# A change to a kernel

A Trainium2 kernel in raw Bass. Each change is traced through the code before it is run; then its result is given, and at the end why.

## The inputs

The reference program's inputs, by name, type and shape:

~~~text
x: float32 [384, 1024]
src: int32 [12672]
dst: int32 [12672]
edge_type_5: int32 [12672]
L0_gnn_edge_type_weights: float32 [4]
L0_gnn_wq: float32 [1024, 1024]
L0_gnn_bq: float32 [1024]
L0_gnn_wk: float32 [1024, 1024]
L0_gnn_bk: float32 [1024]
L0_gnn_wv: float32 [1024, 1024]
L0_gnn_bv: float32 [1024]
L0_gnn_wiq: float32 [1024, 1024]
L0_gnn_biq: float32 [1024]
L0_gnn_wik: float32 [1024, 1024]
L0_gnn_bik: float32 [1024]
L0_gnn_wiv: float32 [1024, 1024]
L0_gnn_biv: float32 [1024]
L0_gnn_wo: float32 [1024, 1024]
L0_gnn_bo: float32 [1024]
L0_ffn_W1: float32 [4096, 1024]
L0_ffn_b1: float32 [4096]
L0_ffn_W2: float32 [1024, 4096]
L0_ffn_b2: float32 [1024]
~~~

## The kernel

This version passes the check below. Parts that the changes do not touch are left out, as marked.

~~~python
import itertools
from contextlib import ExitStack
import concourse.bass as bass
from concourse import mybir
F32 = mybir.dt.float32
F32R = mybir.dt.float32r
BF16 = mybir.dt.bfloat16
F16 = mybir.dt.float16
I32 = mybir.dt.int32
ALU = mybir.AluOpType
ACT = mybir.ActivationFunctionType
AX = mybir.AxisListType
P = 128
N = 384
NT = N // P
D = 1024
KO = D // P
HD = 64
PAIRS = D // (2 * HD)
F = 4 * D
FT = F // P
E = 12672
CH = E // P
CPI = 8
BLOCKS = -(-CH // CPI)
TABLES = 5
CPT = -(-CH // TABLES)
CELL_BLOCKS = (0, 4, *range(CPI, CH, CPI))
COLUMNS = [t * CPT + c for c in range(CPT) for t in range(TABLES) if t * CPT + c < CH]
LOSER = float(1 << 18)
COMPARED = (range(0, 3), range(3, 6), range(6, 8))
STAGE1, STAGE2, STAGE3 = 3 * KO, 4 * KO, 4 * KO + 2 * PAIRS
HALVES = 2 * FT
G_STAGE1, G_VALUES, G_PAIRS = (1, 3, 4, 4, 4, 4, 4, 3), (2, 1, 2, 1, 2, 1, 2, 1), (4, 2, 3, 3, 3, 3, 4, 3)
ETYPES = 4
EPS = 1e-5
UNSET = -3.0e38
NEAREST = 2.0 ** -126
BO_AT = (3, 4, 5)
WO_FIRST = 3
WO_BY_POOL = (3, 4, 6, 7)
WO_IN_SLOT = (1, 2, 0)
H_SCALE = 1024.0
H_SUM_MAX = 1024.0
BANK_PROJ, BANK_SCORE, BANK_TURN, BANK_PV = 0, 3, 5, (2, 7)
BANK_GSUM = 7
BANK_VALUES = (3, 4, 5, 6, 7, 2)
BANK_HID, BANK_Y = 0, 2
VALUE_PARTS = [(n, c) for n in range(NT) for c in range(2)]
H_BANKS = ((2, 7), (0, 1), (2, 7))
O_BANKS = (0, 1, 3, 4, 5, 6)
LAG = 1
TURNS = PAIRS + LAG + 1
Y_PARTS = [(n, c) for n in range(NT) for c in range(2)]
Y_BY_POOL = ((0, 1), (1, 1))
Y_ORDER = (0, 2, 1, 4, 3, 5)
def wait(eng, sem, value):
    if not (isinstance(value, int) and value <= 0):
        eng.wait_ge(sem, value)
def gnn_ffn_kernel(nc, x, edge_rows, edge_cols, edge_w, w_slabs, biases, bo, ffn_slabs, b1, b2, out):
# ... lines 61 to 63 left out
    with ctx:
        def sb(name, shape, dt, scope=ctx):
            return scope.enter_context(nc.sbuf_tensor(name, shape, dt))
        def sem(name):
            return ctx.enter_context(nc.semaphore(name))
        xs = sb("xs", [P, NT, D], F32)
        raw = sb("raw", [P, 3, D], F32)
        w_hi = sb("w_hi", [P, 3, D], F32R)
        w_lo = sb("w_lo", [P, 3, D], F32R)
        hT_hi = sb("hT_hi", [P, KO, N], F32R)
        hT_lo = sb("hT_lo", [P, KO, N], F32R)
        stream = sb("stream", [P, 4, D], F32)
# ... lines 76 to 79 left out
        ones = sb("ones", [P, P], F32)
# ... lines 81 to 85 left out
        gsum = sb("gsum", [P, 2], F32)
        thr = sb("thr", [P, 2], F32)
# ... lines 88 to 126 left out
        wo_hi = sb("wo_hi", [P, KO - 3, D], F32R, late)
        wo_lo = sb("wo_lo", [P, KO - 3, D], F32R, late)
        b2r = sb("b2r", [P, D], F32, late)
        sgn = sb("sgn", [P, 2, 2, D], F16, late)
        tern = sb("tern", [P, 2, 2, D], F16, late)
# ... lines 132 to 137 left out
        bank = [ctx.enter_context(nc.psum_tensor(f"bank{i}", [P, 512], F32)) for i in range(8)]
# ... lines 139 to 141 left out
        key_dram = nc.dram_tensor("key_scratch", [CH * P], F32, kind="Internal").ap()
        tables = [nc.dram_tensor(f"mask_table{t}", [N * N, 1], F32, kind="Internal").ap() for t in range(TABLES)]
# ... lines 144 to 156 left out
        pool_hi, pool_lo = sem("pool_hi"), sem("pool_lo")
        v2_hi_made, v2_lo_made = sem("v2_hi_made"), sem("v2_lo_made")
        wo_lo_made = [sem(f"wo_lo_made{k}") for k in range(3, KO)]
# ... lines 160 to 175 left out
        pv_done, pv_hi, pv_lo = sem("pv_done"), sem("pv_hi"), sem("pv_lo")
        pv_moved, pv_summed = sem("pv_moved"), sem("pv_summed")
        gsum_made, gsum_all = sem("gsum_made"), sem("gsum_all")
# ... lines 179 to 183 left out
        sgn_made, tern_made = sem("sgn_made"), sem("tern_made")
        hid_done, relu_done = sem("hid_done"), sem("relu_done")
        act_hi_made, act_lo_made = sem("act_hi_made"), sem("act_lo_made")
        y_step, y_done, y_scaled, out_done = sem("y_step"), sem("y_done"), sem("y_scaled"), sem("out_done")
# ... lines 188 to 192 left out
        def w2_ready(eng, i, j):
            if i < 2:
                eng.wait_ge(w_lo_made, STAGE2 + 2 * i + j + 1)
            else:
                eng.wait_ge(pool_lo, 2 * i + j - 2 - (i == 2))
        @block.sync
        def _(sp):
# ... lines 200 to 202 left out
            sp.dma_start(rows_i[:], edge_rows).then_inc(rows_in, 16)
            sp.dma_start(raw[:, 0], w_slabs[0]).then_inc(raw_in[0], 16)
            sp.dma_start(cols_i[:], edge_cols).then_inc(edges_in, 16)
            sp.dma_start(bias[:], biases).then_inc(const_in, 16)
            sp.dma_start(raw[:, 1], w_slabs[1]).then_inc(raw_in[1], 16)
            sp.wait_ge(key_made, 1)
            sp.dma_start(key_dram.rearrange("(c p) -> c p", p=P), key_rows[:]).then_inc(key_out, 16)
            def set_table(t):
                sp.dma_start(tables[t].rearrange("(n p m) o -> p n (m o)", n=NT, p=P),
                             (zeros if t else first_table)[:]).then_inc(tables_set[t], 16)
            def fetch_keys(b):
                n = min(CPI, CH - b * CPI)
                wait(sp, keys_used, b - 1)
                sp.dma_start(key_bc[b % 2][:, 0:n * P],
                             key_dram[b * CPI * P:(b * CPI + n) * P].partition_broadcast(P)).then_inc(key_in[b % 2], 16)
            sp.wait_ge(first_made, NT + 1)
            set_table(0)
            sp.wait_ge(key_out, 16)
            fetch_keys(0)
            sp.dma_start(raw[:, 2], w_slabs[2]).then_inc(raw_in[2], 16)
            for t in range(1, 4):
                set_table(t)
            def fetch_gamma(g):
                if g < 3:
                    sp.wait_ge(ln_turned, KO)
                elif g == 3:
                    sp.wait_ge(bo_added, NT)
                else:
                    sp.wait_ge(gamma_done, g - 3)
                sp.dma_start(stream[:, g % 4], ffn_slabs[g]).then_inc(gamma_in[g % 4], 16)
            gammas = itertools.count()
            def fetch_slab(s):
                sp.wait_ge(w_lo_made, s - 2)
                sp.dma_start(raw[:, s % 3], w_slabs[s]).then_inc(raw_in[s % 3], 16)
            for i in range(KO):
                for j in range(3):
# ... lines 239 to 255 left out
            def fetch_pair(i, j):
                if i < 2:
                    sp.wait_ge(w_lo_made, STAGE2 - 2 + 2 * i + j + (i == 1))
                else:
                    w2_ready(sp, i - 1, j)
                slot = (2, 0)[j]
                sp.dma_start(raw[:, slot], w_slabs[STAGE2 + 2 * i + j]).then_inc(raw_in[slot], 16)
            for j in range(2):
                fetch_pair(0, j)
            for _ in range(G_VALUES[KO - 1]):
                fetch_gamma(next(gammas))
            sp.wait_ge(w_lo_made, STAGE2)
            sp.dma_start(raw[:, 1], w_slabs[STAGE3 + 2]).then_inc(raw_in[1], 16)
            for i in range(1, PAIRS + 1):
                for j in range(2):
# ... lines 271 to 282 left out
            for k in range(3, KO):
                slot = WO_IN_SLOT[k % 3]
                if k < 6:
                    sp.wait_ge(pool_lo, (WO_FIRST, 2 * PAIRS - 2, 2 * PAIRS - 1)[k - 3])
                else:
                    sp.wait_ge(wo_lo_made[k - 6], 1)
                sp.dma_start(raw[:, slot], w_slabs[STAGE3 + k]).then_inc(raw_in[slot], 16)
            sp.wait_ge(slab_done, STAGE3)
            sp.dma_start(b2r[:], b2.partition_broadcast(P)).then_inc(b2_in, 16)
            def fetch_ffn(t, u):
                for m in range(2):
                    if isinstance(t, int) and t < 2:
                        sp.wait_ge(gamma_done, HALVES)
                    else:
                        sp.wait_ge(tern_made, t * 2 + m - 3)
                    sp.dma_start(stream[:, 2 * m + u], ffn_slabs[t + m * FT]).then_inc(ffn_in[m][u], 16)
            for u in range(2):
                fetch_ffn(u, u)
# ... lines 301 to 310 left out
        def _(pool):
            g = nc.gpsimd
            g.memset(ones[:], 1.0).then_inc(consts, 1)
            pool.wait_ge(consts, 1)
            g.affine_select(out=ident[:], in_=ones[:], compare_op=ALU.is_equal, fill=0.0, base=0,
# ... lines 316 to 319 left out
            def step(ins):
                pcount[0] += 1
                ins.then_inc(p_pre, 1)
                pool.wait_ge(p_pre, pcount[0])
# ... lines 324 to 330 left out
            step(g.tensor_tensor(ew_n[:, 1], ew_n[:, 0], ew_s[:, 2], ALU.add))
            g.tensor_scalar(ew_n[:, 2], ew_n[:, 1], 8.0, NEAREST, ALU.mult, ALU.max).then_inc(ew_made, 1)
            pool.wait_ge(ew_made, 1)
            step(g.tensor_scalar(on_diag[:], ident[:], ew_n[:, 2, ETYPES - 1:ETYPES], None, ALU.mult))
# ... lines 335 to 338 left out
            pool.wait_ge(w_hi_made, 1)
            g.tensor_tensor(w_lo[:, 0], raw[:, 0], w_hi[:, 0].bitcast(F32), ALU.subtract).then_inc(w_lo_made, 1)
            pool.wait_ge(edges_in, 16)
            step(g.tensor_scalar(value[:], cols_i[:, 2], 0.0, ew_n[:, 2, ETYPES - 1:ETYPES], ALU.is_equal, ALU.mult))
# ... lines 343 to 345 left out
            for c in range(CH):
                t, n = c % TABLES, c // TABLES
                if c in CELL_BLOCKS:
                    pool.wait_ge(cells_made, CELL_BLOCKS.index(c) + 1)
                if n:
                    pool.wait_ge(scattered[t], 16 * n)
                else:
                    pool.wait_ge(tables_set[t], 16)
                g.indirect_dma_start(out=tables[t], out_offset=bass.IndirectOffsetOnAxis(ap=cell[:, c:c + 1], axis=0),
                                     in_=value[:, c:c + 1], in_offset=None, bounds_check=N * N - 1,
                                     oob_is_err=False).then_inc(scattered[t], 16)
            halved = itertools.count(1)
            def split_slot(slot, loads, done):
                pool.wait_ge(raw_in[slot], 16 * loads)
                pool.wait_ge(slab_done, done)
                g.tensor_copy(w_hi[:, slot], raw[:, slot]).then_inc(pool_hi, 1)
                pool.wait_ge(pool_hi, next(halved))
                g.tensor_tensor(w_lo[:, slot], raw[:, slot], w_hi[:, slot].bitcast(F32),
                                ALU.subtract).then_inc(pool_lo, 1)
            def pv_low(f):
                pool.wait_ge(pv_hi, f + 1)
                g.tensor_tensor(hT_lo[:, f], pv_whole[:], hT_hi[:, f].bitcast(F32), ALU.subtract).then_inc(pv_lo, 1)
            for i in range(1, PAIRS):
                split_slot(2, KO + 4 + i, STAGE2 + 2 * i + 1)
                if i > LAG:
                    pv_low(i - LAG - 1)
                split_slot(0, KO + 5 + i, STAGE2 + 2 * i + 2)
                if i == 1:
                    split_slot(1, KO + 4, STAGE2)
            for k in WO_BY_POOL:
                pool.wait_ge(w_hi_made, STAGE2 + 4 + k - 2)
                g.tensor_tensor(wo_lo[:, k - 3], raw[:, WO_IN_SLOT[k % 3]], wo_hi[:, k - 3].bitcast(F32),
                                ALU.subtract).then_inc(wo_lo_made[k - 3], 1)
            pool.wait_ge(b2_in, 16)
            for n in range(NT):
                pool.wait_ge(h2_made[n], 2)
                pool.wait_ge(relu_done, 4 * n + 4)
                g.tensor_tensor(xs[:, n], xs[:, n], b2r[:], ALU.add).then_inc(b2_added, 1)
            pool.wait_ge(b2_added, NT)
            for i, (n, c) in enumerate(Y_BY_POOL):
                at = slice(c * 512, (c + 1) * 512)
                pool.wait_ge(y_scaled, i + 1)
                g.tensor_tensor(xs[:, n, at], xs[:, n, at], raw[:, n, at],
                                ALU.add).then_inc(y_ready[Y_PARTS.index((n, c))], 1)
        @block.scalar
        def _(eng):
            a = nc.scalar
            count = [0]
            def step(ins):
                count[0] += 1
                ins.then_inc(a_pre, 1)
                eng.wait_ge(a_pre, count[0])
# ... lines 398 to 401 left out
            def first_moments():
                eng.wait_ge(x_in[0], 16)
                a.activation(stream[:, 3], xs[:, 0], ACT.Copy, accum_out=sums[:, 0:1]).then_inc(moments, 1)
                eng.wait_ge(moments, 1)
                a.activation(mv[:, 0, 0:1], sums[:, 0:1], ACT.Copy, scale=1.0 / D).then_inc(moments_made, 1)
                a.activation(sums[:, 1:2], sums[:, 0:1], ACT.Copy, scale=-1.0 / D).then_inc(moments, 1)
                eng.wait_ge(moments, 2)
                a.activation(stream[:, 3], xs[:, 0], ACT.Square, bias=sums[:, 1:2],
                             accum_out=sums[:, 2:3]).then_inc(moments, 1)
                eng.wait_ge(moments, 3)
                a.activation(mv[:, 0, 1:2], sums[:, 2:3], ACT.Copy, scale=1.0 / D).then_inc(moments_made, 1)
            first_moments()
            step(a.activation(ew_s[:, 4], ew_s[:, 0], ACT.Sqrt))
            def root(k, tiles):
                eng.wait_ge(var_made, k + 1)
                a.activation(ln_s[:, 1, tiles], ln_s[:, 0, tiles], ACT.Sqrt, scale=0.25).then_inc(sd_made, 1)
            root(0, slice(0, NT))
            def split(s):
                eng.wait_ge(raw_in[s % 3], (s // 3 + 1) * 16)
                wait(eng, slab_done, s - 2)
                a.activation(w_hi[:, s % 3], raw[:, s % 3], ACT.Copy).then_inc(w_hi_made, 1)
            split(0)
            a.activation(ew_s[:, 3], ew_s[:, 0], ACT.Exp, scale=-1.0)
# ... lines 425 to 430 left out
            def magnitudes():
                g = next(gammas)
                eng.wait_ge(gamma_in[g % 4], (g // 4 + 1) * 16)
                a.activation(stream[:, g % 4], stream[:, g % 4], ACT.Abs,
                             accum_out=gacc[:, g:g + 1]).then_inc(gamma_done, 1)
# ... lines 436 to 449 left out
            for b, (n, c) in zip(BANK_VALUES, VALUE_PARTS):
                a.activation(v2[:, n, 4 * c:4 * c + 4, 0:4:3],
                             bank[b][:].rearrange("p (a b c) -> p a b c", a=4, b=2), ACT.Copy).then_inc(v2_hi_made, 1)
            def signs(t, u, m):
                eng.wait_ge(ffn_in[m][u], (t // 2 + 1) * 16 if isinstance(t, int) else t * 8 + 16 - 8 * u)
                wait(eng, tern_made, t * 2 + m - 3)
                a.activation(sgn[:, m, u], stream[:, 2 * m + u], ACT.Sign, bias=thr[:, m:m + 1]).then_inc(sgn_made, 1)
            def split_out(k):
                slot = WO_IN_SLOT[k % 3]
                eng.wait_ge(raw_in[slot], 16 * ((KO + 5, KO + 12, KO + 13)[k % 3] + k // 6))
                eng.wait_ge(slab_done, STAGE3)
                a.activation(wo_hi[:, k - 3], raw[:, slot], ACT.Copy).then_inc(w_hi_made, 1)
            def split_pair(j):
                slot = (2, 0)[j]
                eng.wait_ge(raw_in[slot], 16 * (KO + 4 + j))
                eng.wait_ge(slab_done, STAGE2 + 1 + j)
                a.activation(w_hi[:, slot], raw[:, slot], ACT.Copy).then_inc(w_hi_made, 1)
            def exp(p, k):
                if 0 <= p < PAIRS:
                    eng.wait_ge(score_max, p * 6 + k + 1)
                    a.activation(probs[:, k], probs[:, k], ACT.Exp, bias=sm[:, 0, k:k + 1], scale=-1.0,
                                 accum_out=sm[:, 2, k:k + 1]).then_inc(exped, 1)
            def turn(p, k):
                if 0 <= p < PAIRS:
                    n, h = k // 2, k % 2
                    eng.wait_ge(turned_done, p * 6 + k + 1)
                    a.activation(pT_hi[h][:, :, n * P:(n + 1) * P],
                                 bank[BANK_TURN + (k + 1) % 2][:, 0:N].rearrange("p (a b) -> p a b", a=NT),
                                 ACT.Copy).then_inc(turn_hi, 1)
            def pv_move(p, h):
                if 0 <= p < PAIRS:
                    rows, others = slice(HD * h, HD * h + HD), slice(HD * (1 - h), HD * (1 - h) + HD)
                    eng.wait_ge(pv_done, p * 2 + h + 1)
                    a.activation(pv_tail[rows], bank[BANK_PV[h]][others, 0:N], ACT.Copy).then_inc(pv_moved, 1)
            def pv_out(p):
                if 0 <= p < PAIRS:
                    eng.wait_ge(pv_summed, p * 2 + 2)
                    a.activation(hT_hi[:, p], pv_whole[:], ACT.Copy).then_inc(pv_hi, 1)
            def project_out(i, j):
                if i < PAIRS:
                    eng.wait_ge(slab_done, STAGE2 + 2 * i + j + 1)
                    wait(eng, scored, (i - 2 + j) * 6 + 6)
                    a.activation(qk_hi[i % 2][j][:], bank[BANK_PROJ + j][:, 0:N], ACT.Identity,
                                 bias=bias[:, 3 + j, i:i + 1]).then_inc(proj_hi_made, 1)
            def stage2(i):
                p, f = i - LAG, i - LAG - 1
                def gamma(k):
                    if i < PAIRS and k < G_PAIRS[i]:
                        magnitudes()
                turn(f, 2)
                turn(f, 3)
                gamma(3)
                if i == PAIRS:
                    split_out(3)
                if i == TURNS - 1:
                    split_out(6)
                exp(p, 0)
                exp(p, 1)
                turn(f, 4)
                turn(f, 5)
                if i == PAIRS:
                    split_out(4)
                if i == TURNS - 1:
                    split_out(7)
                    eng.wait_ge(gsum_all, 2)
                    signs(0, 0, 0)
                gamma(2)
                exp(p, 2)
                exp(p, 3)
                if i == PAIRS:
                    split_out(5)
                project_out(i, 0)
                if i == 0:
                    split_pair(0)
                pv_move(f, 0)
                pv_move(f, 1)
                turn(p, 0)
                turn(p, 1)
                gamma(0)
                pv_out(f)
                exp(p, 4)
                exp(p, 5)
                gamma(1)
                project_out(i, 1)
                if i == 0:
                    split_pair(1)
            for i in range(TURNS):
                stage2(i)
            def ln_high(n):
                for half in range(2):
                    eng.wait_ge(ln_turned, KO + 2 * n + half + 1)
                    a.activation(h2_hi[:, half * 4:half * 4 + 4, n * P:(n + 1) * P],
                                 bank[H_BANKS[n][half]][:].rearrange("p (a b) -> p a b", a=4), ACT.Copy,
                                 scale=H_SCALE).then_inc(ln_hi, 1)
            signs(0, 0, 1)
            signs(1, 1, 0)
            root(1, slice(0, 2))
            ln_high(0)
            ln_high(1)
            root(2, slice(2, 3))
            ln_high(2)
            signs(1, 1, 1)
            def relu(t, u):
                eng.wait_ge(hid_done, t + 1)
                wait(eng, act_lo_made, t - 1)
                a.activation(act[:, u], bank[BANK_HID + u][:, 0:N], ACT.Relu, bias=b1s[:, bass.ds(t, 1)],
                             scale=hs[:, 4:5]).then_inc(relu_done, 1)
                eng.wait_ge(relu_done, t + 1)
                wait(eng, y_step, t - 1)
                a.activation(act_hi[:, u], act[:, u], ACT.Copy).then_inc(act_hi_made, 1)
            relu(0, 0)
# ... lines 561 to 572 left out
        def _(dve):
            v = nc.vector
            count = [0]
            def step(ins):
                count[0] += 1
                ins.then_inc(pre, 1)
                dve.wait_ge(pre, count[0])
            def row_keys():
                dve.wait_ge(rows_in, 16)
                v.scalar_tensor_tensor(out=key_rows[:], in0=rows_i[:, 0], scalar=float(N), in1=rows_i[:, 1],
                                       op0=ALU.mult, op1=ALU.add).then_inc(key_made, 1)
            def edge_keys():
                dve.wait_ge(edges_in, 16)
                step(v.scalar_tensor_tensor(out=key_col[:], in0=cols_i[:, 0], scalar=float(N), in1=cols_i[:, 1],
                                            op0=ALU.mult, op1=ALU.add))
            def scales(k, tiles):
                v.tensor_scalar(ln_s[:, 0, tiles], mv[:, tiles, 1], EPS, None, ALU.add).then_inc(var_made, 1)
                dve.wait_ge(sd_made, k + 1)
                step(v.reciprocal(ln_s[:, 2, tiles], ln_s[:, 1, tiles]))
                step(v.tensor_tensor(ln_s[:, 3, tiles], ln_s[:, 2, tiles], ln_s[:, 0, tiles], ALU.mult))
                step(v.scalar_tensor_tensor(out=ln_s[:, 4, tiles], in0=ln_s[:, 3, tiles], scalar=0.25,
                                            in1=ln_s[:, 1, tiles], op0=ALU.mult, op1=ALU.add))
                v.reciprocal(ln_s[:, 5, tiles], ln_s[:, 4, tiles]).then_inc(scale_made, 1)
                dve.wait_ge(scale_made, k + 1)
            def normalized(h, n, half, made):
                at = slice(half * D // 2, (half + 1) * D // 2)
                v.tensor_scalar(h[:, n, at], xs[:, n, at], mv[:, n, 0:1], ln_s[:, 5, n:n + 1], ALU.subtract,
                                ALU.mult).then_inc(made, 1)
            for n in range(1, NT):
                if n == NT - 1:
# ... lines 603 to 614 left out
            def split(s):
                dve.wait_ge(w_hi_made, s + 1)
                v.tensor_tensor(w_lo[:, s % 3], raw[:, s % 3], w_hi[:, s % 3].bitcast(F32),
                                ALU.subtract).then_inc(w_lo_made, 1)
            def compare(b, chunks):
                first, n, keys = b * CPI, min(CPI, CH - b * CPI), key_bc[b % 2]
# ... lines 621 to 623 left out
                if chunks[0] == 0:
                    dve.wait_ge(key_in[b % 2], b // 2 * 16 + 16)
                    wait(dve, cells_made, b + (b > 0))
                for c in chunks:
                    ins = v.scalar_tensor_tensor(out=keys[:, c * P:(c + 1) * P], in0=keys[:, c * P:(c + 1) * P],
                                                 scalar=key_col[:, first + c:first + c + 1], in1=later[:],
                                                 op0=ALU.is_equal, op1=ALU.mult, accum_out=later_n[:, c:c + 1])
                if chunks[-1] == n - 1 or (b == 0 and chunks[-1] == 3):
                    done = chunks[-1] + 1
                    since = 4 if b == 0 and done > 4 else 0
                    ins.then_inc(*((keys_used, 1) if done == n else (first_cells, 1)))
                    if done == n:
                        dve.wait_ge(keys_used, b + 1)
# ... lines 637 to 639 left out
                    v.scalar_tensor_tensor(out=cell[:, at], in0=later_n[:, since:done], scalar=LOSER, in1=key_col[:, at],
                                           op0=ALU.mult, op1=ALU.add).then_inc(cells_made, 1)
            for ko in range(KO):
                dve.wait_ge(ln_hi, ko + 1)
                v.tensor_tensor(hT_lo[:, ko], bank[ko][:, 0:N], hT_hi[:, ko].bitcast(F32),
                                ALU.subtract).then_inc(ln_lo, 1)
            def low_of(out_ap, made, j, b):
                dve.wait_ge(proj_hi_made, made)
                return v.scalar_tensor_tensor(out=out_ap[0], in0=bank[BANK_PROJ + j][:, 0:N], scalar=b,
                                              in1=out_ap[1].bitcast(F32), op0=ALU.add, op1=ALU.subtract)
            def low_q(s):
                i, j = s // 3, s % 3
                low_of((qkv_lo[j][:, i], qkv_hi[j][:, i]), s + 1, j, bias[:, j, i:i + 1]).then_inc(proj_lo_made, 1)
# ... lines 653 to 657 left out
            for s in range(1, STAGE1):
# ... lines 659 to 663 left out
                if s == 2:
                    dve.wait_ge(const_in, 32)
                    step(v.tensor_reduce(hs[:, 0:1], b1c[:], AX.X, ALU.max, apply_absolute_value=True))
                    dve.wait_ge(first_made, NT + 1)
                    v.tensor_scalar(on_diag[:], ones[:], hs[:, 0:1], None, ALU.mult).then_inc(b1_max, 1)
                if s in BO_AT:
                    dve.wait_ge(bo_in, 16)
# ... lines 671 to 674 left out
            def hidden_scale():
                dve.wait_ge(b1_all, 1)
                step(v.tensor_reduce(hs[:, 1:2], bank[BANK_PROJ][:, 0:P], AX.X, ALU.max))
                step(v.tensor_scalar(hs[:, 2:3], hs[:, 1:2], H_SUM_MAX, None, ALU.add))
                step(v.tensor_scalar(hsi[:, 0:1], hs[:, 2:3].bitcast(I32), 23, None, ALU.logical_shift_right))
                step(v.tensor_scalar(hsi[:, 1:2], hsi[:, 0:1], -1.0, 268.0, ALU.mult, ALU.add))
                step(v.tensor_scalar(hsi[:, 2:3], hsi[:, 0:1], 14.0, None, ALU.subtract))
                step(v.tensor_scalar(hs[:, 3:4].bitcast(I32), hsi[:, 1:2], 23, None, ALU.logical_shift_left))
                step(v.tensor_scalar(hs[:, 5:6].bitcast(I32), hsi[:, 2:3], 23, None, ALU.logical_shift_left))
                step(v.tensor_scalar(hs[:, 4:5], hs[:, 3:4], 1.0 / H_SCALE, None, ALU.mult))
                v.tensor_scalar(b1s[:], b1c[:], hs[:, 3:4], None, ALU.mult).then_inc(h_scaled, 1)
            for s in range(STAGE1, STAGE2):
                split(s + 2)
# ... lines 688 to 692 left out
            for k, (b, (n, c)) in enumerate(zip(BANK_VALUES, VALUE_PARTS)):
                dve.wait_ge(v2_hi_made, k + 1)
                v.tensor_tensor(v2[:, n, 4 * c:4 * c + 4, 1:3], bank[b][:].rearrange("p (a b c) -> p a b c", a=4, b=2),
                                v2[:, n, 4 * c:4 * c + 4, 0:4:3].bitcast(F32), ALU.subtract).then_inc(v2_lo_made, 1)
            def make_mask(n):
                dve.wait_ge(table_in[min(n, 1)], 16 * TABLES)
                for t in range(1, TABLES):
                    ins = v.copy_predicated(mask_n[:, n], table_sb[t - 1][:, n].bitcast(I32), table_sb[t - 1][:, n])
                    if t < TABLES - 1:
                        step(ins)
                    else:
                        ins.then_inc(mask_made[n], 1)
            def mask_scores(p, k):
                if 0 <= p < PAIRS:
                    if p == 0:
                        if k % 2 == 0:
                            make_mask(k // 2)
                        dve.wait_ge(mask_made[k // 2], 1)
                    dve.wait_ge(scored, p * 6 + k + 1)
                    v.tensor_tensor_reduce(probs[:, k], bank[BANK_SCORE + k % 2][:, 0:N], mask_n[:, k // 2],
                                           -0.125, 3.4e38, ALU.add, ALU.min, sm[:, 0, k:k + 1]).then_inc(score_max, 1)
            def norm(p, k):
                if 0 <= p < PAIRS:
                    dve.wait_ge(exped, p * 6 + k + 1)
                    v.reciprocal(sm[:, 1, k:k + 1], sm[:, 2, k:k + 1]).then_inc(inv_made, 1)
                    dve.wait_ge(inv_made, p * 6 + k + 1)
                    v.tensor_scalar(probs[:, k], probs[:, k], sm[:, 1, k:k + 1], None, ALU.mult).then_inc(normed, 1)
            def turn(p, k):
                if 0 <= p < PAIRS:
                    n, h = k // 2, k % 2
                    at = slice(n * P, (n + 1) * P)
                    dve.wait_ge(turn_hi, p * 6 + k + 1)
                    v.tensor_tensor(pT_lo[h][:, :, at],
                                    bank[BANK_TURN + (k + 1) % 2][:, 0:N].rearrange("p (a b) -> p a b", a=NT),
                                    pT_hi[h][:, :, at].bitcast(F32), ALU.subtract).then_inc(turn_lo, 1)
            def pv_sum(p, h):
                if 0 <= p < PAIRS:
                    rows = slice(HD * h, HD * h + HD)
                    dve.wait_ge(pv_moved, p * 2 + h + 1)
                    wait(dve, pv_lo, p)
                    v.scalar_tensor_tensor(out=pv_whole[rows], in0=bank[BANK_PV[h]][rows, 0:N],
                                           scalar=bias[rows, 5, p:p + 1], in1=pv_tail[rows],
                                           op0=ALU.add, op1=ALU.add).then_inc(pv_summed, 1)
            def pv_low(p):
                dve.wait_ge(pv_lo, p)
                dve.wait_ge(pv_hi, p + 1)
                v.tensor_tensor(hT_lo[:, p], pv_whole[:], hT_hi[:, p].bitcast(F32), ALU.subtract).then_inc(pv_lo, 1)
            def project_out(i, j):
                if i < PAIRS:
                    low_of((qk_lo[i % 2][j][:], qk_hi[i % 2][j][:]), STAGE1 + 2 * i + j + 1, j,
                           bias[:, 3 + j, i:i + 1]).then_inc(proj_lo_made, 1)
            def split_pair(j):
                slot = (2, 0)[j]
                dve.wait_ge(w_hi_made, STAGE2 + 3 + j)
                v.tensor_tensor(w_lo[:, slot], raw[:, slot], w_hi[:, slot].bitcast(F32),
                                ALU.subtract).then_inc(w_lo_made, 1)
            def sum_magnitudes():
                dve.wait_ge(gamma_done, HALVES)
                for m in range(2):
                    ins = v.tensor_reduce(gsum[:, m:m + 1], gacc[:, m * FT:(m + 1) * FT], AX.X, ALU.add)
                ins.then_inc(gsum_made, 1)
            def thresholds():
                dve.wait_ge(gsum_all, 1)
                step(v.tensor_scalar(gsum[:], bank[BANK_GSUM][:, 0:2], 1.0 / (F * D), None, ALU.mult))
                v.tensor_scalar(thr[:], gsum[:], EPS, 0.5, ALU.add, ALU.mult).then_inc(gsum_all, 1)
            def stage2(i):
                p, f = i - LAG, i - LAG - 1
                turn(f, 2)
                turn(f, 3)
                norm(f, 4)
                norm(f, 5)
                if i == TURNS - 1:
                    thresholds()
                mask_scores(p, 0)
                mask_scores(p, 1)
                turn(f, 4)
                turn(f, 5)
                if i == PAIRS:
                    sum_magnitudes()
                mask_scores(p, 2)
                mask_scores(p, 3)
                norm(p, 0)
                norm(p, 1)
                project_out(i, 0)
                if i == 0:
                    split_pair(0)
                pv_sum(f, 0)
                pv_sum(f, 1)
                if i == PAIRS:
                    dve.wait_ge(w_hi_made, STAGE2 + 4 + 3)
                    v.tensor_tensor(wo_lo[:, 2], raw[:, WO_IN_SLOT[2]], wo_hi[:, 2].bitcast(F32),
                                    ALU.subtract).then_inc(wo_lo_made[2], 1)
                turn(p, 0)
                turn(p, 1)
                mask_scores(p, 4)
                mask_scores(p, 5)
                if f >= PAIRS - 2:
                    pv_low(f)
                norm(p, 2)
                norm(p, 3)
                project_out(i, 1)
                if i == 0:
                    split_pair(1)
            for i in range(TURNS):
                stage2(i)
            def ternary(t, u, m):
                dve.wait_ge(sgn_made, t * 2 + m + 1)
                if m == 0:
                    wait(dve, hid_done, t - 1)
                else:
                    wait(dve, y_step, t - 1)
                v.scalar_tensor_tensor(out=tern[:, m, u], in0=stream[:, 2 * m + u], scalar=thr[:, m:m + 1],
                                       in1=sgn[:, m, u], op0=ALU.is_gt, op1=ALU.min).then_inc(tern_made, 1)
            def residual(k):
                n, c = Y_PARTS[k]
                at = slice(c * 512, (c + 1) * 512)
                dve.wait_ge(bo_added, n + 1)
                dve.wait_ge(o_done, k + 1)
                v.tensor_tensor(xs[:, n, at], xs[:, n, at], bank[O_BANKS[k]][:], ALU.add).then_inc(x_added, 1)
            def statistics(k):
                n, c = Y_PARTS[k]
                dve.wait_ge(x_added, k + 1)
                return v.bn_stats(stats[:, n, c], xs[:, n, c * 512:(c + 1) * 512])
            def ln_low(n):
                for half in range(2):
                    at = (slice(None), slice(half * 4, half * 4 + 4), slice(n * P, (n + 1) * P))
                    dve.wait_ge(ln_hi, KO + 2 * n + half + 1)
                    v.scalar_tensor_tensor(out=h2_lo[at], in0=bank[H_BANKS[n][half]][:].rearrange(
                        "p (a b) -> p a b", a=4), scalar=H_SCALE, in1=h2_hi[at],
                        op0=ALU.mult, op1=ALU.subtract).then_inc(ln_lo, 1)
            ternary(0, 0, 0)
            ternary(0, 0, 1)
            ternary(1, 1, 0)
            for n in range(2):
                residual(2 * n)
                residual(2 * n + 1)
                statistics(2 * n)
                step(statistics(2 * n + 1))
                ins = v.bn_aggr(mv[:, n], stats[:, n])
            step(ins)
            scales(1, slice(0, 2))
            for n in range(2):
                for half in range(2):
                    normalized(raw, n, half, h2_made[n])
            residual(4)
            statistics(4)
# ... lines 839 to 847 left out
            def act_low(t, u):
                dve.wait_ge(act_hi_made, t + 1)
                v.tensor_tensor(act_lo[:, u], act[:, u], act_hi[:, u], ALU.subtract).then_inc(act_lo_made, 1)
            act_low(0, 0)
            ternary(1, 1, 1)
# ... lines 853 to 859 left out
            for k, (n, c) in enumerate(Y_PARTS):
                if (n, c) not in Y_BY_POOL:
                    dve.wait_ge(y_done, k + 1)
                    at = slice(c * 512, (c + 1) * 512)
                    v.scalar_tensor_tensor(out=xs[:, n, at], in0=bank[BANK_Y + 2 * n + c][:], scalar=hs[:, 5:6],
                                           in1=xs[:, n, at], op0=ALU.mult, op1=ALU.add).then_inc(y_ready[k], 1)
        @block.tensor
        def _(pe):
# ... lines 868 to 876 left out
            def passes(outp, l_hi, l_lo, r_hi, r_lo, first, last):
                t_.matmul(outp, l_hi, r_hi, start=first, stop=False)
                t_.matmul(outp, l_hi, r_lo, start=False, stop=False)
                return t_.matmul(outp, l_lo, r_hi, start=False, stop=last)
            def project(j, slot, r_hi, r_lo, kos):
                for ko in kos:
                    w = slice(ko * P, (ko + 1) * P)
                    ins = passes(bank[BANK_PROJ + j][:, 0:N], w_hi[:, slot, w], w_lo[:, slot, w], r_hi[:, ko], r_lo[:, ko],
                                 ko == 0, ko == KO - 1)
                if kos[-1] == KO - 1:
                    ins.then_inc(slab_done, 1)
# ... lines 888 to 900 left out
            def project1(i, j):
                wait(pe, proj_lo_made, i * 3 + j - 2)
                pe.wait_ge(w_lo_made, i * 3 + j + 1)
                project(j, j, hT_hi, hT_lo, range(KO))
# ... lines 905 to 910 left out
            for ko in range(KO):
# ... lines 912 to 919 left out
                if ko == 1:
                    pe.wait_ge(b1_max, 1)
                    pe.wait_ge(proj_lo_made, STAGE1 - 2)
                    t_.transpose(bank[BANK_PROJ][:, 0:P], on_diag[:], ident[:]).then_inc(b1_all, 1)
            def out_part(y, kos):
                n, c = Y_PARTS[y]
                if kos[0] == 0:
                    if y == 0:
                        pe.wait_ge(proj_lo_made, STAGE1 + 2 * PAIRS)
                    elif y == 2:
                        pe.wait_ge(score_max, 6 * PAIRS)
                    elif y == 4:
                        pe.wait_ge(turn_lo, 6 * PAIRS)
                for ko in kos:
                    pe.wait_ge(pv_lo, ko + 1)
                    if ko < 3:
                        pe.wait_ge(pool_lo, (WO_FIRST, 2 * PAIRS - 2, 2 * PAIRS - 1)[ko])
                    else:
                        pe.wait_ge(wo_lo_made[ko - 3], 1)
                    hi, lo = (w_hi[:, WO_IN_SLOT[ko]], w_lo[:, WO_IN_SLOT[ko]]) if ko < 3 else \
                             (wo_hi[:, ko - 3], wo_lo[:, ko - 3])
                    nodes_at, at = slice(n * P, (n + 1) * P), slice(c * 512, (c + 1) * 512)
                    ins = passes(bank[O_BANKS[y]][:], hT_hi[:, ko, nodes_at], hT_lo[:, ko, nodes_at], hi[:, at], lo[:, at],
                                 ko == 0, ko == KO - 1)
                if kos[-1] == KO - 1:
                    ins.then_inc(o_done, 1)
            def proj(i, part):
                j, kos = part // 3, ((0, 1, 2), (3, 4, 5), (6, 7))[part % 3]
                if i < PAIRS:
                    if part % 3 == 0:
                        pe.wait_ge(proj_lo_made, STAGE1 + (2 * i - 1 + j if i else 0))
                        if i == 0 and j == 0:
                            pe.wait_ge(h_scaled, 1)
                        w2_ready(pe, i, j)
                    project(j, (2, 0)[j], qkv_hi[j], qkv_lo[j], kos)
                elif i == PAIRS:
                    for y in range(2):
                        out_part(y, (part,))
            def score(p, n):
                if not 0 <= p < PAIRS:
                    return
                if n == 0:
                    pe.wait_ge(proj_lo_made, STAGE1 + 2 * p + 2)
                    if p == 0:
                        pe.wait_ge(v2_lo_made, len(VALUE_PARTS))
                wait(pe, score_max, p * 6 + 2 * n)
                at = slice(n * P, (n + 1) * P)
                (q_hi, k_hi), (q_lo, k_lo) = qk_hi[p % 2], qk_lo[p % 2]
# ... lines 968 to 974 left out
            def turn(p, k):
                if not 0 <= p < PAIRS:
                    return
                pe.wait_ge(normed, p * 6 + k + 1)
                wait(pe, turn_lo, p * 6 + k - 1)
                for n in range(NT):
                    ins = t_.transpose(bank[BANK_TURN + (k + 1) % 2][:, n * P:(n + 1) * P],
                                       probs[:, k, n * P:(n + 1) * P], ident[:])
                ins.then_inc(turned_done, 1)
            def pv(p, h):
                if not 0 <= p < PAIRS:
                    return
                pe.wait_ge(turn_lo, p * 6 + 5 + h)
                wait(pe, pv_summed, p * 2 - 1 + h)
                if p == PAIRS - 1 and h == 1:
                    pe.wait_ge(gsum_all, 2)
                for m in range(NT):
                    for part in (pT_hi[h], pT_lo[h]):
                        ins = t_.matmul(bank[BANK_PV[h]][:, 0:N], v2_of[h][:, m, p], part[:, m],
                                        start=m == 0 and part is pT_hi[h], stop=m == NT - 1 and part is pT_lo[h])
                ins.then_inc(pv_done, 1)
            def stage2(i):
                p, f = i - LAG, i - LAG - 1
                proj(i, 0)
                score(p, 0)
                proj(i, 1)
                turn(f, 4)
                turn(f, 5)
                score(p, 1)
                proj(i, 2)
                pv(f, 0)
                pv(f, 1)
                turn(p, 0)
                turn(p, 1)
                proj(i, 3)
                score(p, 2)
                proj(i, 4)
                proj(i, 5)
                turn(p, 2)
                turn(p, 3)
            for i in range(TURNS - 1):
                stage2(i)
            last = PAIRS - 1
            for y in range(2):
                out_part(y, (6,))
            pe.wait_ge(gsum_made, 1)
            pe.wait_ge(pv_summed, 2 * PAIRS - 2)
            t_.matmul(bank[BANK_GSUM][:, 0:2], ones[:], gsum[:], start=True, stop=True).then_inc(gsum_all, 1)
            out_part(2, range(4))
            turn(last, 4)
            turn(last, 5)
            out_part(2, range(4, 7))
            out_part(3, range(3))
            pv(last, 0)
            pv(last, 1)
            out_part(3, range(3, 7))
            out_part(4, range(2))
            def turn_tile(n):
                for half in range(2):
                    pe.wait_ge(h2_made[n], half + 1)
                    if n == 2:
                        pe.wait_ge(ln_lo, KO + half + 1)
                    for k in range(4):
                        ko = half * 4 + k
                        ins = t_.transpose(bank[H_BANKS[n][half]][:, k * P:(k + 1) * P], raw[:, n, ko * P:(ko + 1) * P],
                                           ident[:])
                    ins.then_inc(ln_turned, 1)
            def hidden(t, u, nodes_from=0, nodes_to=N, kos=range(KO)):
                pe.wait_ge(tern_made, t * 2 + 1)
                wait(pe, relu_done, t - 1)
                at = slice(nodes_from, nodes_to)
                for ko in kos:
                    for part, h in enumerate((h2_hi, h2_lo)):
                        ins = t_.matmul(bank[BANK_HID + u][:, at], tern[:, 0, u, ko * P:(ko + 1) * P], h[:, ko, at],
                                        start=(ko == 0 and part == 0), stop=(ko == KO - 1 and part == 1))
                if nodes_to == N and kos[-1] == KO - 1:
                    ins.then_inc(hid_done, 1)
            for y in range(4):
                out_part(y, (KO - 1,))
            out_part(4, range(2, KO))
            out_part(5, range(6))
            turn_tile(0)
            out_part(5, range(6, KO))
            turn_tile(1)
            pe.wait_ge(ln_lo, KO + 4)
            hidden(0, 0, 0, 2 * P)
            hidden(1, 1, 0, 2 * P)
            turn_tile(2)
            for half in range(2):
                pe.wait_ge(ln_lo, KO + 5 + half)
                hidden(0, 0, 2 * P, N, range(half * 4, half * 4 + 4))
            hidden(1, 1, 2 * P)
            def output(t, u, first=False, last=False):
                pe.wait_ge(tern_made, t * 2 + 2)
                pe.wait_ge(act_lo_made, t + 1)
                for n in range(NT):
# ... lines 1071 to 1079 left out
                if not last:
                    ins.then_inc(y_step, 1)
            output(0, 0, first=True)
            with pe.Fori(1, FT // 2) as i:
# ... lines 1084 to 1090 left out
def kernel(x, src, dst, edge_type_5, L0_gnn_edge_type_weights, L0_gnn_wq, L0_gnn_bq, L0_gnn_wk, L0_gnn_bk,
# ... lines 1092 to 1096 left out
    def slabs(w):
        w = np.asarray(w)
        o, i = w.shape
        return w.reshape(o // P, P, i // P, P).transpose(0, 3, 2, 1).reshape(o // P, P, i)
    def turns(*ws):
        s = np.stack([slabs(w) for w in ws], axis=1)
        return s.reshape(-1, P, D)
    def columns(a):
        return np.ascontiguousarray(np.asarray(a).reshape(-1, P).T)
# ... lines 1106 to 1108 left out
    def chunks(a):
        return np.asarray(a).reshape(CH, P)[COLUMNS]
# ... lines 1111 to 1123 left out
    args = [nc.dram_tensor(k, v.shape, mybir.dt.from_np(v.dtype), kind="ExternalInput").ap() for k, v in arrays.items()]
    out = nc.dram_tensor("out", (N, D), F32, kind="ExternalOutput").ap()
# ... lines 1126 to 1129 left out
~~~

## The check

Each version is built for the chip and then run in the instruction-level simulator with its race detector on. The run must end, and the outputs must be finite and agree with the reference within bounds. A version can fail by a data race, a semaphore race, a deadlock, NaN or inf, wrong values, a read of memory that it has not written, or a refusal by the build. The simulator fills memory that was never written with NaN and refuses most reads of bytes that still belong to an earlier tile.

## Change 1, to the kernel above

~~~diff
--- before.py
+++ after.py
@@ -21,14 +21,14 @@
 FT = F // P
 E = 12672
 CH = E // P
-CPI = 8
+CPI = 9
 BLOCKS = -(-CH // CPI)
 TABLES = 5
 CPT = -(-CH // TABLES)
 CELL_BLOCKS = (0, 4, *range(CPI, CH, CPI))
 COLUMNS = [t * CPT + c for c in range(CPT) for t in range(TABLES) if t * CPT + c < CH]
 LOSER = float(1 << 18)
-COMPARED = (range(0, 3), range(3, 6), range(6, 8))
+COMPARED = (range(0, 3), range(3, 6), range(6, 9))
 STAGE1, STAGE2, STAGE3 = 3 * KO, 4 * KO, 4 * KO + 2 * PAIRS
 HALVES = 2 * FT
 G_STAGE1, G_VALUES, G_PAIRS = (1, 3, 4, 4, 4, 4, 4, 3), (2, 1, 2, 1, 2, 1, 2, 1), (4, 2, 3, 3, 3, 3, 4, 3)
@@ -355,13 +355,18 @@
                                      in_=value[:, c:c + 1], in_offset=None, bounds_check=N * N - 1,
                                      oob_is_err=False).then_inc(scattered[t], 16)
             halved = itertools.count(1)
+            def pieces(n):
+                return [slice(j * D // n, (j + 1) * D // n) for j in range(n)]
             def split_slot(slot, loads, done):
                 pool.wait_ge(raw_in[slot], 16 * loads)
                 pool.wait_ge(slab_done, done)
-                g.tensor_copy(w_hi[:, slot], raw[:, slot]).then_inc(pool_hi, 1)
+                for at in pieces(2):
+                    ins = g.tensor_copy(w_hi[:, slot, at], raw[:, slot, at])
+                ins.then_inc(pool_hi, 1)
                 pool.wait_ge(pool_hi, next(halved))
-                g.tensor_tensor(w_lo[:, slot], raw[:, slot], w_hi[:, slot].bitcast(F32),
-                                ALU.subtract).then_inc(pool_lo, 1)
+                for at in pieces(4):
+                    ins = g.tensor_tensor(w_lo[:, slot, at], raw[:, slot, at], w_hi[:, slot, at].bitcast(F32), ALU.subtract)
+                ins.then_inc(pool_lo, 1)
             def pv_low(f):
                 pool.wait_ge(pv_hi, f + 1)
                 g.tensor_tensor(hT_lo[:, f], pv_whole[:], hT_hi[:, f].bitcast(F32), ALU.subtract).then_inc(pv_lo, 1)
@@ -374,8 +379,10 @@
                     split_slot(1, KO + 4, STAGE2)
             for k in WO_BY_POOL:
                 pool.wait_ge(w_hi_made, STAGE2 + 4 + k - 2)
-                g.tensor_tensor(wo_lo[:, k - 3], raw[:, WO_IN_SLOT[k % 3]], wo_hi[:, k - 3].bitcast(F32),
-                                ALU.subtract).then_inc(wo_lo_made[k - 3], 1)
+                for at in pieces(4):
+                    ins = g.tensor_tensor(wo_lo[:, k - 3, at], raw[:, WO_IN_SLOT[k % 3], at],
+                                          wo_hi[:, k - 3, at].bitcast(F32), ALU.subtract)
+                ins.then_inc(wo_lo_made[k - 3], 1)
             pool.wait_ge(b2_in, 16)
             for n in range(NT):
                 pool.wait_ge(h2_made[n], 2)
@@ -502,7 +509,8 @@
                 if i == PAIRS:
                     split_out(3)
                 if i == TURNS - 1:
-                    split_out(6)
+                    eng.wait_ge(gsum_all, 2)
+                    signs(0, 0, 0)
                 exp(p, 0)
                 exp(p, 1)
                 turn(f, 4)
@@ -510,14 +518,13 @@
                 if i == PAIRS:
                     split_out(4)
                 if i == TURNS - 1:
-                    split_out(7)
-                    eng.wait_ge(gsum_all, 2)
-                    signs(0, 0, 0)
+                    signs(0, 0, 1)
                 gamma(2)
                 exp(p, 2)
                 exp(p, 3)
                 if i == PAIRS:
                     split_out(5)
+                    split_out(6)
                 project_out(i, 0)
                 if i == 0:
                     split_pair(0)
@@ -530,6 +537,8 @@
                 exp(p, 4)
                 exp(p, 5)
                 gamma(1)
+                if i == PAIRS:
+                    split_out(7)
                 project_out(i, 1)
                 if i == 0:
                     split_pair(1)
@@ -541,7 +550,6 @@
                     a.activation(h2_hi[:, half * 4:half * 4 + 4, n * P:(n + 1) * P],
                                  bank[H_BANKS[n][half]][:].rearrange("p (a b) -> p a b", a=4), ACT.Copy,
                                  scale=H_SCALE).then_inc(ln_hi, 1)
-            signs(0, 0, 1)
             signs(1, 1, 0)
             root(1, slice(0, 2))
             ln_high(0)
@@ -705,7 +713,7 @@
             def mask_scores(p, k):
                 if 0 <= p < PAIRS:
                     if p == 0:
-                        if k % 2 == 0:
+                        if k in (2, 4):
                             make_mask(k // 2)
                         dve.wait_ge(mask_made[k // 2], 1)
                     dve.wait_ge(scored, p * 6 + k + 1)
@@ -753,8 +761,16 @@
                 ins.then_inc(gsum_made, 1)
             def thresholds():
                 dve.wait_ge(gsum_all, 1)
-                step(v.tensor_scalar(gsum[:], bank[BANK_GSUM][:, 0:2], 1.0 / (F * D), None, ALU.mult))
+                step(v.tensor_scalar(gsum[:], bank[BANK_GSUM][:, N:N + 2], 1.0 / (F * D), None, ALU.mult))
                 v.tensor_scalar(thr[:], gsum[:], EPS, 0.5, ALU.add, ALU.mult).then_inc(gsum_all, 1)
+            def ternary(t, u, m):
+                dve.wait_ge(sgn_made, t * 2 + m + 1)
+                if m == 0:
+                    wait(dve, hid_done, t - 1)
+                else:
+                    wait(dve, y_step, t - 1)
+                v.scalar_tensor_tensor(out=tern[:, m, u], in0=stream[:, 2 * m + u], scalar=thr[:, m:m + 1],
+                                       in1=sgn[:, m, u], op0=ALU.is_gt, op1=ALU.min).then_inc(tern_made, 1)
             def stage2(i):
                 p, f = i - LAG, i - LAG - 1
                 turn(f, 2)
@@ -763,12 +779,15 @@
                 norm(f, 5)
                 if i == TURNS - 1:
                     thresholds()
+                    ternary(0, 0, 0)
                 mask_scores(p, 0)
                 mask_scores(p, 1)
                 turn(f, 4)
                 turn(f, 5)
                 if i == PAIRS:
                     sum_magnitudes()
+                if i == TURNS - 1:
+                    ternary(0, 0, 1)
                 mask_scores(p, 2)
                 mask_scores(p, 3)
                 norm(p, 0)
@@ -776,6 +795,7 @@
                 project_out(i, 0)
                 if i == 0:
                     split_pair(0)
+                    make_mask(0)
                 pv_sum(f, 0)
                 pv_sum(f, 1)
                 if i == PAIRS:
@@ -795,14 +815,6 @@
                     split_pair(1)
             for i in range(TURNS):
                 stage2(i)
-            def ternary(t, u, m):
-                dve.wait_ge(sgn_made, t * 2 + m + 1)
-                if m == 0:
-                    wait(dve, hid_done, t - 1)
-                else:
-                    wait(dve, y_step, t - 1)
-                v.scalar_tensor_tensor(out=tern[:, m, u], in0=stream[:, 2 * m + u], scalar=thr[:, m:m + 1],
-                                       in1=sgn[:, m, u], op0=ALU.is_gt, op1=ALU.min).then_inc(tern_made, 1)
             def residual(k):
                 n, c = Y_PARTS[k]
                 at = slice(c * 512, (c + 1) * 512)
@@ -820,8 +832,6 @@
                     v.scalar_tensor_tensor(out=h2_lo[at], in0=bank[H_BANKS[n][half]][:].rearrange(
                         "p (a b) -> p a b", a=4), scalar=H_SCALE, in1=h2_hi[at],
                         op0=ALU.mult, op1=ALU.subtract).then_inc(ln_lo, 1)
-            ternary(0, 0, 0)
-            ternary(0, 0, 1)
             ternary(1, 1, 0)
             for n in range(2):
                 residual(2 * n)
@@ -986,8 +996,6 @@
                     return
                 pe.wait_ge(turn_lo, p * 6 + 5 + h)
                 wait(pe, pv_summed, p * 2 - 1 + h)
-                if p == PAIRS - 1 and h == 1:
-                    pe.wait_ge(gsum_all, 2)
                 for m in range(NT):
                     for part in (pT_hi[h], pT_lo[h]):
                         ins = t_.matmul(bank[BANK_PV[h]][:, 0:N], v2_of[h][:, m, p], part[:, m],
@@ -1004,6 +1012,9 @@
                 proj(i, 2)
                 pv(f, 0)
                 pv(f, 1)
+                if i == PAIRS:
+                    pe.wait_ge(gsum_made, 1)
+                    t_.matmul(bank[BANK_GSUM][:, N:N + 2], ones[:], gsum[:], start=True, stop=True).then_inc(gsum_all, 1)
                 turn(p, 0)
                 turn(p, 1)
                 proj(i, 3)
@@ -1015,20 +1026,15 @@
             for i in range(TURNS - 1):
                 stage2(i)
             last = PAIRS - 1
-            for y in range(2):
-                out_part(y, (6,))
-            pe.wait_ge(gsum_made, 1)
-            pe.wait_ge(pv_summed, 2 * PAIRS - 2)
-            t_.matmul(bank[BANK_GSUM][:, 0:2], ones[:], gsum[:], start=True, stop=True).then_inc(gsum_all, 1)
             out_part(2, range(4))
             turn(last, 4)
             turn(last, 5)
             out_part(2, range(4, 7))
-            out_part(3, range(3))
+            for y in range(2):
+                out_part(y, (6,))
             pv(last, 0)
             pv(last, 1)
-            out_part(3, range(3, 7))
-            out_part(4, range(2))
+            out_part(3, range(7))
             def turn_tile(n):
                 for half in range(2):
                     pe.wait_ge(h2_made[n], half + 1)
@@ -1051,7 +1057,7 @@
                     ins.then_inc(hid_done, 1)
             for y in range(4):
                 out_part(y, (KO - 1,))
-            out_part(4, range(2, KO))
+            out_part(4, range(KO))
             out_part(5, range(6))
             turn_tile(0)
             out_part(5, range(6, KO))
~~~

### Trace

1. The hunks in order.
 - Constants: `CPI` 8 to 9 and `COMPARED` last range to 9. Touches `BLOCKS`, `CELL_BLOCKS`, `key_bc`, `later_n`.
 - Pool: `split_slot` and the `wo_lo` loop write in pieces, with one increment on the last (`pool_hi`, `pool_lo`, `wo_lo_made`).
 - Scalar: `split_out(6)`, `split_out(7)` move from stage 9 to stage 8; `signs(0,0,0)`, `signs(0,0,1)` move earlier in stage 9.
 - Vector: `make_mask(0)` moves to stage 0; thresholds read bank 7 at columns 384:386; `ternary(0,0,0)` and `(0,0,1)` move into stage 9.
 - Tensor: `gsum_all` wait removed from `pv(7,1)`; the `gsum` matmul moves into stage 8, columns 384:386, without its `pv_summed` wait; `out_part` calls are reordered.

2. Block constants. CH = 99, so BLOCKS = 11, each with 9 chunks. `range(9, 99, 9)` has 10 entries, so `CELL_BLOCKS` has 12. Block 0 gives two `cells_made` increments and the others one: 12 in all. Before block b the wait is b + 1 for b > 0, which matches. Is a chunk dropped? Ranges 0:3, 3:6, 6:9 cover nine. `fetch_keys` uses `CPI`. The callers of `compare` and the key buffer declarations are left out, so that part stays open; the two key blocks, if sized by `CPI`, grow by 2 * 128 * 4 = 1024 bytes, and no total can be formed.

3. Pool pieces. `pieces(2)` is 0:512, 512:1024; `pieces(4)` covers four runs of 256. Each Q7 core serves its own 16 partitions and takes its share of one instruction after the previous one, and the counter fires once all eight cores finish, as the Trainium skill's GPSIMD Engine Reference states. Does the last increment cover the first pieces? Each core must have finished its earlier shares, so yes. The subtraction follows `pool.wait_ge(pool_hi, next(halved))`, on the same partitions. Counts stay one per split: `pool_lo` reaches 3 + 6 * 2 = 15.

4. Scalar splits. `w_hi_made` is 36 before `split_out(3)`: 34 splits and two pairs. Calls 3, 4, 5, 6, 7 give 37 to 41. Pool waits 32 + 4 + k - 2: 37, 38, 40, 41. Vector waits 39 for k = 5. The order of calls is unchanged. Does `split_out(6)` in stage 8 block? Its slab load waits `wo_lo_made[0]`, which Pool makes after count 37 and after its loop to i = 7. That loop's last `pv_low` is f = 5, whose `pv_hi` 6 comes from scalar stage 7. The load for k = 5 needs `pool_lo` 15, also reached there. `split_out(7)` needs `wo_lo_made[1]`, after count 38. Neither depends on later scalar work, so no cycle.

5. Signs and ternary. In stage 9 the scalar queue issues `turn(7,2)`, `turn(7,3)`, then waits `gsum_all` 2. Vector reaches `thresholds()` after `turn(7,2)`, `turn(7,3)`, `norm(7,4)`, `norm(7,5)`; `exped` 47 and 48 come from scalar stage 8. Then sign 1 feeds `ternary(0,0,0)`, both engines take turns 4 and 5, sign 2 feeds `ternary(0,0,1)`. The `sgn_made` waits 1, 2, 3 keep their order. `ffn_in` depends on `gamma_done` 64: 27 + 12 + 25 magnitudes, complete in scalar stage 7. No cycle. `sgn` and `tern` are in the `late` scope; `gsum_all` 2 follows `mask_scores(7,5)` and so every score matmul. The neighbours of that scope are left out.

6. `make_mask(0)` in stage 0 waits `table_in[0]`. Could the table load sit behind something vector has yet to do? `split_pair(1)` is after it on vector and raises `w_lo_made` to 36. `fetch_pair(1, j)` waits 33 and 34, already met; `fetch_pair(2, 1)` waits 36 and would stall until the mask is made. A cycle needs the table load queued behind that fetch. The load is in left-out lines, so this is open, not a finding. In stage 1, `k in (2, 4)` makes masks 1 and 2, and k = 0, 1 wait on `mask_made[0]` from stage 0. Each mask is made once.

7. Reordered `out_part`. `y = 2` starts first after `score_max` 48, bank 3. `out_part(3, range(7))` takes bank 4, also past that wait. `y = 4` waits `turn_lo` 48 before bank 5, with `kos[0] == 0` still true for `range(KO)`. Every y covers ko 0 to 7 once, with start at 0, and `o_done` comes in order 0 to 5. Closed.

8. Removed wait in `pv(7,1)`. Can it write bank 7 while vector reads columns 384:386? It waits `turn_lo` 42 + 6 = 48, made by vector `turn(7,5)`. Vector finishes the first threshold instruction through `step` before that turn. The order stands by `pe.wait_ge(turn_lo, p * 6 + 5 + h)`. Its `start=True` clears bits, not data.

9. The moved matmul. Stage 8 issues `pv(6,0)`, `pv(6,1)`, then `pe.wait_ge(gsum_made, 1)` and a write to `bank[BANK_GSUM][:, N:N + 2]`, which is bank 7. `pv(6,1)` also writes bank 7, columns 0:384, and its last matmul raises `pv_done` to 14. Scalar `pv_move(6,1)` waits just that, then reads `bank[7][0:64, 0:384]`. Vector `pv_sum(6,1)` reads rows 64:128 after `pv_moved` 14. Is either read finished before the new write? The old line `pe.wait_ge(pv_summed, 2 * PAIRS - 2)`, value 14, gave that order and is gone.

10. Does `gsum_made` supply it instead? `sum_magnitudes()` stands in vector stage 8 before `pv_sum(6,0)`, and needs only `gamma_done` 64, met from scalar stage 7. Vector must pass it before `pv_sum(6,1)`, so `gsum_made` cannot imply the read. `pv_lo` waits from `out_part` in `proj(8, ...)` reach 3 by part 2, far below 7. `pv(6,1)` itself waits `pv_summed` 13 - 0, that is 2 * 6 - 1 + 1 = 12, which covers pair 5 only. Nothing orders the write with the two reads.

11. Do disjoint columns save it? The byte ranges 0:384 and 384:386 do not overlap, and the clear of written-bits leaves the data. But the `ones` stationary gives 128 output partitions, hence all four quadrants. The Trainium skill's PSUM page states that a tensor-engine write and another engine's read on one bank and quadrant collide whatever the columns, and that ordering must be by bank and quadrant. The same two semaphore events release both sides, so both are ready near one another.

12. Value paths. If the accesses miss each other, the sum is right: `gsum` is stable, thresholds wait `gsum_all` 1, and vector's increment makes 2. Later uses of bank 7 are ordered by step 8 and by `h2_made` for `turn_tile(0)`.

13. Weighing. The unordered bank 7 access of steps 9 to 11 is present in the printed program, though its bytes are disjoint, so it counts only if the check works by bank. The table load of step 6 and the space of step 2 are open. The forecast is a PSUM bank conflict between the `gsum` matmul and the reads of `pv_move(6,1)` or `pv_sum(6,1)`.

Verdict before the run: it fails with a data race (chance of passing: 36 in 100).

### Result

The version failed with a data race.

~~~text
PsumBankConflict: PSUM bank conflict (core 0): Activation READ(bank7) and the earlier PE WRITE(bank7) both use PSUM bank 7, partitions 0-31, and nothing orders them: the earlier instruction is PE instruction #1496 and engine Activation is only synchronized with PE instructions through #1495.
Prior Instruction I-4112 :  PE Matmult wait:S[gsum_made]>=1 out=[dt.float32@bank7_set+384:[[512, 128], [1, 2]]] in=[dt.float32@gsum_set:[[2, 128], [1, 2]], dt.float32@ones_set:[[128, 128], [1, 128]]] start_tensor_calc=True stop_tensor_calc=True tile_size=(128, 128) tile_position=(0, 0)  update:S[gsum_all]++1
Current Instruction I-1660 : ACT Activation wait:S[pv_done]>=14 out=[dt.float32@pv_tail_set+24576:[[384, 64], [1, 384]]] in=[dt.float32@bank7_set:[[512, 64], [1, 384]], 0, 1, 0] func=ActivationFunctionType.Copy  update:S[pv_moved]++1
~~~

## Trying a fix

Steps 9 to 11 found this fault. PE instruction #1496, I-4112, is the moved gsum matmul at bank7+384; the Activation I-1660, waiting for pv_done 14, is pv_move(6,1). The repair restores the deleted wait for pv_summed 14 ahead of the matmul.

~~~diff
--- before.py
+++ after.py
@@ -1015,4 +1015,5 @@
                 if i == PAIRS:
                     pe.wait_ge(gsum_made, 1)
+                    pe.wait_ge(pv_summed, 2 * PAIRS - 2)
                     t_.matmul(bank[BANK_GSUM][:, N:N + 2], ones[:], gsum[:], start=True, stop=True).then_inc(gsum_all, 1)
                 turn(p, 0)
~~~

Count 14 of pv_summed follows both vector reads of pair 6, and each follows its pv_moved, so both engines have left bank 7. No cycle shows: scores and turns that vector needs are issued earlier on the tensor queue, and split_out(5) and split_out(6) before pv_move need only Pool work that ends after scalar stage 7. The remaining risk is a second fault in stage 9 or the tail, where left-out lines place the late tensors. Chance of passing: 80 in 100.

The patched version passed the check.

The run confirms that a wait for `pv_summed` 14 removes the conflict; the patched version was not run on a chip. It cures the fault. It gives up overlap: turns of pair 7 and `proj(8, 3)` queue behind the pair 6 sums. The forecast's "need only Pool work" is false: `split_out(5)` and `split_out(6)` also wait for `slab_done` 48 from the tensor engine, and `split_out(6)` rests on `split_out(3)` of scalar stage 8.

## Why change 1 failed

The deciding rule is the check's bank rule, which the Trainium skill's PSUM page also gives: accesses by two engines to one bank and quadrant must be ordered, whatever the columns. Before the change, `pe.wait_ge(pv_summed, 2 * PAIRS - 2)` stood before the matmul and ordered it after the pair 6 reads of bank 7.

A chip is exposed too (not run): the page reports error 1004 and wrong read data when such accesses overlap.

The trace in hindsight. Steps 9, 10 and 11 hold on the lost order and the bank rule. Three statements are false. Step 1 says that both sign calls move earlier in stage 9; `signs(0, 0, 1)` stood after the stage loop and moves into stage 9. Step 10 writes "`pv_summed` 13 - 0"; the expression `p * 2 - 1 + h` with p = 6, h = 1 is 12, which the same sentence then reaches. Step 11 says "The same two semaphore events release both sides"; the matmul waits for `gsum_made` and PE order, the scalar read for `pv_done` 14. The result settles step 13's doubt whether the check works by bank. The patched version's pass, with the lines of steps 2 and 6 unchanged, also closes the open space question and the `table_in` order under the simulator; both rested on left-out lines.

To carry over. When a PSUM write is moved next to another write of the same bank and quadrant, check that every reader released by the earlier write's semaphore is finished, or that the moved write precedes that increment; disjoint columns do not help.
